# A change to a kernel

A Trainium2 kernel in raw Bass. Each change is traced through the code before it is run; then its result is given, and at the end why.

## The inputs

The reference program's inputs, by name, type and shape:

~~~text
x: float32 [8, 128, 256]
fside_S2_0: float32 [128]
ctx_2048: float32 [8, 128, 256]
L0_attn_Wq: float32 [256, 256]
L0_attn_Wk: float32 [256, 64]
L0_attn_Wv: float32 [256, 64]
L0_attn_Wo: float32 [256, 256]
L0_xattn_k: float32 [16, 256]
L0_ffn_w1: float32 [1024, 256]
L0_ffn_w2: float32 [1024, 256]
L0_ffn_w3: float32 [256, 1024]
~~~

## The kernel

This version passes the check below. Parts that the changes do not touch are left out, as marked.

~~~python
import concourse.bass as bass
import concourse.mybir as mybir
from contextlib import ExitStack
F32 = mybir.dt.float32
BF16 = mybir.dt.bfloat16
F16 = mybir.dt.float16
I8 = mybir.dt.int8
ALU = mybir.AluOpType
ACT = mybir.ActivationFunctionType
AX = mybir.AxisListType
P = 128
B = 8
C = 256
CK = C // P
NH, NKV, HD = 16, 4, 16
GRP = NH // NKV
QKW = (NH + NKV) * HD
QKVW = QKW + NKV * HD
PARTS = 6
NMR = 32
HP = P // 2
AUG = 7
STK = PARTS * HD + AUG
VC = 32
NV = 5
NRING = 4
NRAW = 4
HH = NH // 2
G, NI = 16, 8
U = 4
HB = B // 2
ROUNDS = 2 * G
NPAIR = ROUNDS // 2
SHARES = 4
NSLOT = 4
FF = 1024
FK = FF // P
QG = 64
QB = 127.0
LN_EPS = 1e-5
Q_EPS = 1e-5
X_LIFT, H_LIFT = 11, 8
T_COS, T_SIN, T_ID, T_MASK, T_AUG, T_SEL = 0, QKW, 2 * QKW, 2 * QKW + P, 2 * QKW + 2 * P, 2 * QKW + 2 * P + (NH + NKV) * AUG
T_END = T_SEL + HH
def at_step(stage, b, *which):
    if 0 <= b < B:
        stage(b, *which)
STATS_GROUPS = (slice(0, 1), slice(1, 2), slice(2, 4), slice(4, 6), slice(6, B))
def stats_group(b):
    return [n for n, seqs in enumerate(STATS_GROUPS) if seqs.start <= b < seqs.stop][0]
def decoder_layer(nc, x, x_t, ctx_g, skip, filt, wqkv, wo, w1t, w2t, w3t, table, out):
    with ExitStack() as stack:
        def sb(name, shape, dt=F32):
            return stack.enter_context(nc.sbuf_tensor(name, shape, dt))
        sems = {}
        def sem(name):
            if name not in sems:
                sems[name] = stack.enter_context(nc.semaphore(name))
            return sems[name]
# ... lines 60 to 112 left out
        sw = sb("sw", [P, 3])
        NX, NF = C // QG, FF // QG
# ... lines 115 to 134 left out
        hq = kv[:, :, :, :, :].rearrange("p (u v) m j i -> p u (v m j i)", u=2)
        ham = sb("ham", [P, 2, NF])
        hrc = sb("hrc", [P, 2, NF])
        hsc = sb("hsc", [P, 2, NF])
        hinv_up = sb("hinv_up", [P, 2])
        hinv = sb("hinv", [P, 2])
        htop = sb("htop", [P, 2])
        hrel = sb("hrel", [P, 2, NF])
        hout = sb("hout", [P, B])
# ... lines 144 to 146 left out
        hi8 = sb("hi8", [P, 2, FF], I8)
        hhi = sb("hhi", [P, 2, FK, P], F16)
        hlo = sb("hlo", [P, 2, FK, P], F16)
# ... lines 150 to 153 left out
        ring = stack.enter_context(nc.psum_tensor("ring", [P, NRING, 512], F32))
        duo = stack.enter_context(nc.psum_tensor("pq_pproj", [P, 2, 512], F32))
        pt = stack.enter_context(nc.psum_tensor("pt", [P, 512], F32))
        pacc = stack.enter_context(nc.psum_tensor("pacc", [P, 512], F32))
# ... lines 158 to 160 left out
        def qT(b):
            return turned[b % 3][:, 0:NH, :]
        def kT(b):
            return turned[b % 3][:, NH:, :]
        def turn_count(b):
            return 16 * ((b - 2) // 3 + 1)
        def split(t, n):
            return t.rearrange("p (g e) -> p g e", g=n)
        def repeat(t):
            return t[:, :].rearrange("p (o k) -> p o k", o=1).broadcast_to([P, GRP, P])
        def pair_bank(pair):
            return (pproj[:, :], duo[:, 0, :])[pair % 2]
        def hidden_banks(b):
            return (ring[:, 2, :], ring[:, 3, :]) if b == B - 1 else (duo[:, 0, :], pproj[:, :])
        def qkv_bank(b):
            return pacc if b in (1, 3, 5) else pproj
        def gate_banks(b):
            return duo if b == 0 else ring[:, 2:4, :]
        def down_bank(b):
            return pt if b == B - 2 else pacc
        def over(t, n):
            return t.rearrange("p (g o) -> p g o", o=1).broadcast_to([P, t.shape[1], n])
        @block.sync
        def _(sp):
            def load_turned(n, seqs):
                sp.dma_start(xT[:, :, seqs, :].rearrange("p k b t -> p k (b t)"),
                             x_t[:, seqs.start * P:seqs.stop * P].rearrange("(k p) n -> p k n", p=P)).then_inc(sem(f"xT_in{n}"), 16)
            sp.dma_start(wqkv_s[:, :, :], wqkv.rearrange("(k p) n -> p k n", p=P)).then_inc(sem("wqkv_in"), 16)
            sp.dma_start(xs[:, 0, :], x[0, :, :]).then_inc(sem("x_in0"), 16)
            load_turned(0, slice(0, 2))
            sp.dma_start(xs[:, 1, :], x[1, :, :]).then_inc(sem("x_in1"), 16)
            load_turned(1, slice(2, 4))
            sp.dma_start(xs[:, 2:4, :], x[2:4, :, :].rearrange("b p c -> p b c")).then_inc(sem("x_in2"), 16)
            load_turned(2, slice(4, B))
            sp.dma_start(xs[:, 4:B, :], x[4:B, :, :].rearrange("b p c -> p b c")).then_inc(sem("x_in3"), 16)
            sp.dma_start(wo_s[:, :, :], wo.rearrange("(k p) n -> p k n", p=P)).then_inc(sem("wo_in"), 16)
            sp.dma_start(skip_b[:, :], skip.rearrange("(o d) -> o d", o=1).broadcast_to([P, P])).then_inc(sem("skip_in"), 16)
            for half in range(2):
                sp.dma_start(cT[:, half, :, :, :].rearrange("p g m i -> p (g m i)"), ctx_g[:, half, :])\
                    .then_inc(sem(f"ctx_in{half}"), 16)
            for name, w, dst in (("w1_in", w1t, w1f), ("w2_in", w2t, w2f), ("w3_in", w3t, w3f)):
                sp.dma_start(dst[:, :, :], w.rearrange("(k p) n -> p k n", p=P)).then_inc(sem(name), 16)
            for u in range(U):
                sp.dma_start(toep[:, u, :], filt[u, :, :]).then_inc(sem(f"toep_in{u}"), 16)
            sp.wait_ge(sem("pads_ready"), 2)
            for b in range(2, B):
                sp.wait_ge(sem("k_hi_ready"), 2 * (b + 1))
                sp.wait_ge(sem("k_mid_ready"), b + 1)
                sp.wait_ge(sem("low_ready"), 2 * (b + 1))
                if b >= 3:
                    sp.wait_ge(sem("scoresT_ps"), 2 * (b - 2))
                sp.dma_start(turned[b % 3], qk[b % 2][:, :, :].rearrange("p h c -> p (h c)"), transpose=True)\
                    .then_inc(sem(f"qkT_in{b % 3}"), 16)
            for t in range(U, ROUNDS):
                sp.wait_ge(sem("conv_done"), t - U + 1)
                sp.dma_start(toep[:, t % U, :], filt[t % G, :, :]).then_inc(sem(f"toep_in{t % U}"), 16)
            for b in range(B):
                sp.wait_ge(sem("out_ready"), b + 1)
                sp.dma_start(out[b, :, :], res[:, b % 2, :]).then_inc(sem(f"out_stored{b % 2}"), 16)
            for u in range(2):
                sp.wait_ge(sem(f"out_stored{u}"), 16 * B // 2)
        @block.tensor
        def _(pe):
            mm, tr = nc.tensor.matmul, nc.tensor.transpose
            def weight_means():
                pe.wait_ge(sem("mean_c_ready"), 1)
                pe.wait_ge(sem("wqkv_in"), 16)
                for k in range(CK):
                    last = mm(ring[:, 0, 0:QKVW], mean_c[:, :], wqkv_s[:, k, :], start=(k == 0), stop=(k == CK - 1))
                last.then_inc(sem("wmean_ps"), 1)
            owner = []
            def pt_owner(name, value):
                owner[:] = [(name, value)]
            def pt_free(e):
                for name, value in owner:
                    e.wait_ge(sem(name), value)
            def qkv(b):
                if b in (0, 2, 4):
                    pe.wait_ge(sem(f"xT_in{b // 2}"), 16)
                if b == 0:
                    pe.wait_ge(sem("wqkv_ready"), 1)
                if b >= 2:
                    pe.wait_ge(sem("raw_ready"), b if b == B - 1 else b - 1)
                for k in range(CK):
                    last = mm(qkv_bank(b)[:, 0:QKVW], xT[:, k, b, :], wqkv_s[:, k, :], start=(k == 0), stop=(k == CK - 1))
                last.then_inc(sem("qkv_ps"), 1)
# ... lines 247 to 259 left out
            def t_k(b):
                u = b % 2
                pt_free(pe)
                for g in range(NKV):
                    last = tr(pt_bf[0:STK, g * P:(g + 1) * P], qk[u][:, NH + g, 0:STK], ident_bf[:, :])
                last.then_inc(sem("kT_ps"), 1)
                pt_owner("kT_ready", b + 1)
            def block_masks(r, weights, moving):
                for turn in range(2):
                    for n in range(2):
                        side = slice(n * HP, n * HP + HP)
                        bank = ring[side, 2 * r + (turn + n) % 2, :].rearrange("p (i k) -> p i k", i=GRP)
                        last = mm(bank[:, :, side], weights[side, side],
                                  moving[side, side].rearrange("p (o k) -> p o k", o=1).broadcast_to([HP, GRP, HP]),
                                  start=False, stop=True, tile_position=(n * HP, n * HP), skip_group_check=True)
                return last
# ... lines 276 to 294 left out
            def t_m(b, r):
                u = b % 2
                pe.wait_ge(sem("nm_ready"), 4 * b + 2 * (r + 1))
                pt_free(pe)
                tr(pt_bf[:, 0:P], nm_parts[:, u, r, :], ident_bf[:, :]).then_inc(sem("nmT_ps"), 1)
                pt_owner("nmT_ready", 2 * b + r + 1)
# ... lines 301 to 327 left out
            def t_p(b):
                pe.wait_ge(sem("pv_ready"), b + 1)
                if b == 0:
                    pe.wait_ge(sem("qT_ready1"), 2)
                else:
                    pe.wait_ge(sem("at_ready"), b)
                for i in range(GRP):
                    last = tr(duo[:, 0, i * P:(i + 1) * P], pv[:, b % 2, i, :], ident)
                last.then_inc(sem("pvT_ps"), 1)
            def t_a(b):
                u = b % 2
                pe.wait_ge(sem("at_ready"), b + 1)
                for k in range(CK):
                    last = tr(pacc[:, k * P:(k + 1) * P], at[:, u, k * P:(k + 1) * P], ident)
                last.then_inc(sem("atT_ps"), 1)
            def project(b):
                u = b % 2
                pe.wait_ge(sem("atT_ready"), b + 1)
                if b == 0:
                    pe.wait_ge(sem("wo_in"), 16)
                for k in range(CK):
                    last = mm(pacc[:, 0:C], atT[:, u, k, :], wo_s[:, k, :], start=(k == 0), stop=(k == CK - 1))
                last.then_inc(sem("proj_ps"), 1)
            def t_v(b):
                u = b % 2
                pe.wait_ge(sem("vn_ready"), b + 1)
                pt_free(pe)
                for k in range(CK):
                    last = tr(pt[:, k * P:(k + 1) * P], vn[:, u, k * P:(k + 1) * P], ident)
                last.then_inc(sem("vT_ps"), 1)
                pt_owner("vT_ready", b + 1)
# ... lines 359 to 371 left out
            def keep_warm(bank, n):
                for _ in range(n):
                    mm(bank, blank[:, 0:P], blank[:, :], start=True, stop=True)
# ... lines 375 to 443 left out
            def scale_means():
                pe.wait_ge(sem("asum_ready"), 3)
                pe.wait_ge(sem("ones_ready"), 1)
                pe.wait_ge(sem("x2_ready"), B)
                mm(pacc[:, 0:3], mean_ones[:, :], asum[:, :], start=True, stop=True).then_inc(sem("sw_ps"), 1)
            def t_xq(b):
                pe.wait_ge(sem("xq_ready"), b // 2 + 1)
                if b == 0:
                    pe.wait_ge(sem("vT_ready"), B)
                pt_free(pe)
                for k in range(CK):
                    last = mm(pt[:, k * P:(k + 1) * P], xq[:, b, k * P:(k + 1) * P], ident, is_transpose=True,
                              start=(k == 0), stop=(k == CK - 1))
                last.then_inc(sem("xqT_ps"), 1)
            def less_xhi(b):
                u = b % 2
                pe.wait_ge(sem("xhi_ready"), b + 1)
                mm(pt[:, 0:C], neg_ident_bf[:, :], xhi[:, u, :, :].rearrange("p k t -> p (k t)"), start=False, stop=True,
                   skip_group_check=True)\
                    .then_inc(sem("xlo_ps"), 1)
                pt_owner("xlo_ready", b + 1)
            def up(b, m):
                u = b % 2
                pe.wait_ge(sem("xlo_ready"), b + 1)
                if b == 0:
                    pe.wait_ge(sem("signs_ready"), 3)
                    if m == 0:
                        pe.wait_ge(sem("x3_ready"), 2)
                    else:
                        pe.wait_ge(sem("z_ready"), NPAIR - 1)
                elif b == 1 and m == 0:
                    pe.wait_ge(sem("z_ready"), NPAIR + 1)
                else:
                    pe.wait_ge(sem(("gate_ready", "hid_ready")[m]), b)
                w = (w1s, w2s)[m]
                for f in range(2):
                    n = 0
                    for part in (xhi, xlo):
                        for k in range(CK):
                            last = mm((gate_banks(b), ring)[m][:, f, :], part[:, u, k, :], w[:, k, f * 512:(f + 1) * 512],
                                      start=(n == 0), stop=(n == 2 * CK - 1))
                            n += 1
                last.then_inc(sem(("gate_ps", "up_ps")[m]), 1)
            def t_h(b):
                u = b % 2
                pe.wait_ge(sem("hq_ready"), b + 1)
                if b == B - 1:
                    pe.wait_ge(sem("gate_ready"), B)
                elif b >= 1:
                    pe.wait_ge(sem("hlo_ready"), 2 * b)
                else:
                    pe.wait_ge(sem("x3_ready"), B // 2)
                for k in range(FK):
                    bank = hidden_banks(b)[k // 4]
                    last = mm(bank[:, (k % 4) * P:(k % 4 + 1) * P], hq[:, u, k * P:(k + 1) * P], ident,
                              is_transpose=True, start=(k % 4 == 0), stop=(k % 4 == 3))
                    if k % 4 == 3:
                        last.then_inc(sem("hT_ps"), 1)
            def less_hhi(b):
                u = b % 2
                for j in range(2):
                    pe.wait_ge(sem("hhi_ready"), 2 * b + j + 1)
                    mm(hidden_banks(b)[j], neg_ident_bf[:, :], hhi[:, u, 4 * j:4 * j + 4, :].rearrange("p k t -> p (k t)"),
                       start=False, stop=True, skip_group_check=True).then_inc(sem("hlo_ps"), 1)
            def down(b):
                u = b % 2
                if b == B - 2:
                    pe.wait_ge(sem("xlo_ready"), B)
                elif b >= 1:
                    pe.wait_ge(sem("out_ready"), min(b, B - 2))
                for k in range(FK):
                    mm(down_bank(b)[:, 0:C], hhi[:, u, k, :], w3s[:, k, :], start=(k == 0), stop=False)
            def down_low(b):
                u = b % 2
                for k in range(FK):
                    if k % 4 == 0:
                        pe.wait_ge(sem("hlo_ready"), 2 * b + k // 4 + 1)
                    last = mm(down_bank(b)[:, 0:C], hlo[:, u, k, :], w3s[:, k, :], start=False, stop=(k == FK - 1))
                last.then_inc(sem("down_ps"), 1)
            pe.wait_ge(sem("neg_ready"), 1)
            for t in range(10, ROUNDS):
                conv(t)
                if t == G + 7:
                    scale_means()
                if t in (G + 4, G + 5):
                    t_o(2 * (t - G - 4))
                    t_o(2 * (t - G - 4) + 1)
            t_xq(0)
            less_xhi(0)
            pe.wait_ge(sem("sw_ready"), 2)
            for s in range(B + 2):
                at_step(up, s, 0)
                at_step(t_h, s - 2)
                at_step(up, s, 1)
                if s == 0:
# ... lines 539 to 546 left out
        def _(act):
            copy = nc.scalar.copy
            act.dma_start(tab[:, :], table).then_inc(sem("table_in"), 16)
            def e_qkv(b):
                u = b % 2
                act.wait_ge(sem("qkv_ps"), b + 1)
                if b >= NRAW:
                    act.wait_ge(sem("rot_ready"), b - NRAW + 1)
                    act.wait_ge(sem("vaug_ready"), b - NRAW + 1)
                act.wait_ge(sem("rs1_ready"), stats_group(b) + 1)
                nc.scalar.activation(raw[:, b % NRAW, :], qkv_bank(b)[:, 0:QKVW], ACT.Copy, scale=rs1[:, b:b + 1])\
                    .then_inc(sem("raw_ready"), 1)
            def hi_parts(b):
# ... lines 560 to 564 left out
                if b >= 4:
                    act.wait_ge(sem(f"qkT_in{(b - 2) % 3}"), turn_count(b - 2))
                q = split(rot[:, u, 0:NH * HD], NH)
                k = split(rot[:, u, NH * HD:QKW], NKV)
                dst = qk[u][:, 0:NH, 0:3 * HD].rearrange("p h (s d) -> p h s d", s=3)
                copy(dst, q.rearrange("p h (o d) -> p h o d", o=1).broadcast_to([P, NH, 3, HD])).then_inc(sem("hi_ready"), 1)
# ... lines 571 to 574 left out
            def mids(b):
                u = b % 2
                act.wait_ge(sem("rest_ready"), b + 1)
                q = split(rest[:, u, 0:NH * HD], NH)
                k = split(rest[:, u, NH * HD:QKW], NKV)
                dst = qk[u][:, 0:NH, 3 * HD:5 * HD].rearrange("p h (s d) -> p h s d", s=2)
                copy(dst, q.rearrange("p h (o d) -> p h o d", o=1).broadcast_to([P, NH, 2, HD]))\
                    .then_inc(sem("mid_ready"), 1)
                kd = qk[u][:, NH:NH + NKV, :]
                copy(kd[:, :, HD:2 * HD], k).then_inc(sem("mid_ready"), 1)
                copy(kd[:, :, 4 * HD:5 * HD], k).then_inc(sem("k_mid_ready"), 1)
            def e_k(b):
                u = b % 2
                act.wait_ge(sem("kT_ps"), b + 1)
                if b >= 2:
                    act.wait_ge(sem("scoresT_ps"), 2 * (b - 1))
                copy(kT(b)[0:STK, :, :].rearrange("p g t -> p (g t)"), pt_bf[0:STK, 0:NKV * P]).then_inc(sem("kT_ready"), 1)
            def e_m(b, r):
                u = b % 2
                act.wait_ge(sem("nmT_ps"), 2 * b + r + 1)
                if b >= 2:
                    act.wait_ge(sem("scoresT_ps"), 2 * (b - 2) + r + 1)
                copy(nmT[:, u, r, :], pt_bf[:, 0:P]).then_inc(sem("nmT_ready"), 1)
            def exps(b, r):
                u = b % 2
                act.wait_ge(sem("scoresT_ps"), 2 * b + r + 1)
                if b >= 2:
                    act.wait_ge(sem("values_ps"), b - 1)
                src = ring[:, 2 * r:2 * r + 2, :].rearrange("p g t -> p (g t)")
                nc.scalar.activation(pT[:, u, 8 * r:8 * r + 8, :].rearrange("p h t -> p (h t)"), src, ACT.Exp)\
                    .then_inc(sem("exp_done"), 1)
            def e_pv(b):
                act.wait_ge(sem("values_ps"), b + 1)
                if b >= 2:
                    act.wait_ge(sem("pvT_ps"), b - 1)
                copy(pv[:, b % 2, :, :].rearrange("p i t -> p (i t)"), pacc[:, :]).then_inc(sem("pv_ready"), 1)
            def e_a(b):
                u = b % 2
                act.wait_ge(sem("atT_ps"), b + 1)
                if b >= 2:
                    act.wait_ge(sem("proj_ps"), b - 1)
                copy(atT[:, u, :, :].rearrange("p k t -> p (k t)"), pacc[:, 0:C]).then_inc(sem("atT_ready"), 1)
            def e_v(b):
                act.wait_ge(sem("vT_ps"), b + 1)
                copy(vT[:, b // HB, :, b % HB::HB, :].rearrange("p g k i -> p k g i"),
                     pt[:, 0:C].rearrange("p (k g i) -> p k g i", k=CK, g=G)).then_inc(sem("vT_ready"), 1)
# ... lines 621 to 624 left out
            copy(mask_bf[:, :], tab[:, T_MASK:T_MASK + P]).then_inc(sem("consts_ready"), 1)
            copy(sel_bf[:, :, :], over(tab[:, T_SEL:T_SEL + HH], P)).then_inc(sem("consts_ready"), 1)
            e_qkv(0)
            e_qkv(1)
# ... lines 629 to 668 left out
            def e_xq(b):
                u = b % 2
                act.wait_ge(sem("xqT_ps"), b + 1)
                if b >= 2:
                    act.wait_ge(sem("up_ps"), b - 1)
                copy(xhi[:, u, :, :].rearrange("p k t -> p (k t)"), pt[:, 0:C]).then_inc(sem("xhi_ready"), 1)
            def silu(b):
                u = b % 2
                act.wait_ge(sem("gate_ps"), b + 1)
                if b == 0:
                    act.wait_ge(sem("sw_ready"), 2)
                if b >= 2:
                    act.wait_ge(sem("hid_ready"), b - 1)
                nc.scalar.activation(gate[:, u, :], gate_banks(b)[:, 0:2, :].rearrange("p g t -> p (g t)"), ACT.Silu,
                                     scale=sw[:, 0:1]).then_inc(sem("gate_ready"), 1)
            def round_h(b):
                u = b % 2
                act.wait_ge(sem("hscaled"), b + 1)
                if b >= 2:
                    act.wait_ge(sem("hq_ready"), b - 1)
                copy(hi8[:, u, :], hv[:, u, :]).then_inc(sem("hround_ready"), 1)
            def e_h(b, j):
                u = b % 2
                act.wait_ge(sem("hT_ps"), 2 * b + j + 1)
                if b >= 2:
                    act.wait_ge(sem("down_ps"), b - 1)
                src = hidden_banks(b)[j]
                copy(hhi[:, u, 4 * j:4 * j + 4, :].rearrange("p k t -> p (k t)"), src).then_inc(sem("hhi_ready"), 1)
            def low_x(b):
                u = b % 2
                act.wait_ge(sem("xlo_ps"), b + 1)
                copy(xlo[:, u, :, :].rearrange("p k t -> p (k t)"), pt[:, 0:C]).then_inc(sem("xlo_ready"), 1)
            def low_h(b, j):
                u = b % 2
                act.wait_ge(sem("hlo_ps"), 2 * b + j + 1)
                src = hidden_banks(b)[j]
                copy(hlo[:, u, 4 * j:4 * j + 4, :].rearrange("p k t -> p (k t)"), src).then_inc(sem("hlo_ready"), 1)
            def norm3(b):
                act.wait_ge(sem("nb3_ready"), b // HB + 1)
                nc.scalar.activation(x3n[:, b, :], xs[:, b, :], ACT.Identity, bias=nb3[:, b:b + 1], scale=rs3[:, b:b + 1])\
                    .then_inc(sem("x3n_ready"), 1)
            for b in range(HB):
                norm3(b)
            e_xq(0)
            low_x(0)
            for s in range(B + 2):
                at_step(silu, s)
                at_step(e_h, s - 2, 0)
                at_step(e_h, s - 2, 1)
                if s > 1 and s < B:
                    at_step(round_h, s - 1)
                at_step(e_xq, s + 1)
                at_step(low_h, s - 2, 0)
                at_step(low_h, s - 2, 1)
                at_step(low_x, s + 1)
                if s == 1:
                    round_h(0)
                if s in (2, 3):
                    norm3(2 * s)
                    norm3(2 * s + 1)
        @block.vector
        def _(v):
            V = nc.vector
            tt, ts = V.tensor_tensor, V.tensor_scalar
            def wait(name, value):
                v.wait_ge(sem(name), value)
            def stats1(b):
                wait(f"x_in{min(b, 2)}", 16)
                V.bn_stats(st1[:, b, :], xs[:, b, :]).then_inc(sem("st1_ready"), 1)
                wait("st1_ready", b + 1)
                V.bn_aggr(mv1[:, b, :], st1[:, b, :]).then_inc(sem("mv1_ready"), 1)
                wait("mv1_ready", b + 1)
                ts(ve1[:, b:b + 1], mv1[:, b, 1:2], LN_EPS, None, ALU.add).then_inc(sem("ve1_ready"), 1)
            def stats1_of(*seqs):
                wait("x_in2" if seqs[0] < 4 else "x_in3", 16)
                for b in seqs:
                    V.bn_stats(st1[:, b, :], xs[:, b, :]).then_inc(sem("st1_ready"), 1)
            def moments1(n):
                seqs = STATS_GROUPS[n]
                for b in range(seqs.start, seqs.stop):
                    wait("st1_ready", b + 1)
                    V.bn_aggr(mv1[:, b, :], st1[:, b, :]).then_inc(sem("mv1_ready"), 1)
                wait("mv1_ready", seqs.stop)
                ts(ve1[:, seqs], mv1[:, seqs, 1], LN_EPS, None, ALU.add).then_inc(sem("ve1_ready"), 1)
            def centre_weights():
                wait("wmean_ps", 1)
                tt(wqkv_s[:, :, :], wqkv_s[:, :, :],
                   ring[:, 0, 0:QKVW].rearrange("p (o n) -> p o n", o=1).broadcast_to([P, CK, QKVW]), ALU.subtract)\
                    .then_inc(sem("wqkv_ready"), 1)
            def first_cosines(b):
                wait("raw_ready", b + 1)
                if b:
                    wait("rot_ready", b)
                tt(rot_a[:, :], raw[:, b, 0:QKW], tab[:, T_COS:T_COS + QKW], ALU.mult).then_inc(sem("first_cos"), 1)
            def rope(b):
                u = b % 2
                if b < 2:
                    wait("first_cos", b + 1)
                else:
                    wait("cos_terms", b - 1)
                wait("sin_terms", 2 * (b + 1))
                if b >= 2:
                    wait("hi_ready", 2 * (b - 1))
                    wait("k_hi_ready", 2 * (b - 1))
                tt(rot[:, u, :], rot_a[:, :], rot_b[:, :], ALU.add).then_inc(sem("rot_ready"), 1)
            def rests(b):
                u = b % 2
                wait("hi_ready", 2 * (b + 1))
                tt(split(rest[:, u, :], NH + NKV), split(rot[:, u, :], NH + NKV), qk[u][:, :, 0:HD], ALU.subtract)\
                    .then_inc(sem("rest_ready"), 1)
            def lows(b):
                u = b % 2
                wait("mid_ready", 2 * (b + 1))
                r = split(rest[:, u, :], NH + NKV)
                tt(qk[u][:, 0:NH, 5 * HD:6 * HD], r[:, 0:NH, :], qk[u][:, 0:NH, 3 * HD:4 * HD], ALU.subtract)\
                    .then_inc(sem("low_ready"), 1)
                tt(qk[u][:, NH:NH + NKV, 2 * HD:3 * HD], r[:, NH:NH + NKV, :], qk[u][:, NH:NH + NKV, HD:2 * HD],
                   ALU.subtract).then_inc(sem("low_ready"), 1)
            def e_q(b, r):
                u = b % 2
                wait("qT_ps", 2 * b + r + 1)
                if b >= 2:
                    wait("scoresT_ps", 2 * (b - 1))
                V.tensor_copy(qT(b)[0:STK, 8 * r:8 * r + 8, :].rearrange("p h t -> p (h t)"), pq[0:STK, :])\
                    .then_inc(sem(f"qT_ready{r}"), 1)
            def maxima(b, r):
# ... lines 795 to 799 left out
                V.tensor_reduce(nmax[:, u, heads],
                                ring[:, 2 * r:2 * r + 2, :].rearrange("p g (i k) -> p (g i) k", i=GRP),
                                AX.X, ALU.max, negate=True).then_inc(sem("max_done"), 1)
                wait("max_done", 2 * b + r + 1)
                if b >= 2:
# ... lines 805 to 808 left out
                found = split(nmax[:, u, heads], 2)
                V.tensor_copy(groups[:, :, 0:GRP], found).then_inc(sem("nm_ready"), 1)
                wait("nm_ready", 4 * b + 2 * r + 1)
                tt(groups[:, :, GRP:2 * GRP], found, groups[:, :, 0:GRP], ALU.subtract).then_inc(sem("nm_ready"), 1)
            def normalise(b):
                u = b % 2
# ... lines 815 to 824 left out
            def residual2(b):
                u = b % 2
                wait("proj_ps", b + 1)
                tt(xs[:, b, :], pacc[:, 0:C], xs[:, b, :], ALU.add).then_inc(sem("x2_ready"), 1)
            def moments2(b):
                u = b % 2
                wait("x2_ready", b + 1)
                V.bn_stats(st2[:, u, :], xs[:, b, :]).then_inc(sem("st2_ready"), 1)
                wait("st2_ready", b + 1)
                V.bn_aggr(mv2[:, u, :], st2[:, u, :]).then_inc(sem("mv2_ready"), 1)
                wait("mv2_ready", b + 1)
                ts(ve2[:, u:u + 1], mv2[:, u, 1:2], LN_EPS, None, ALU.add).then_inc(sem("ve2_ready"), 1)
            def norm2(b):
                u = b % 2
                wait("rs2_ready", b + 1)
                if b >= 2:
                    wait("vT_ps", b - 1)
                ts(vn[:, u, :], xs[:, b, :], mv2[:, u, 0:1], rs2[:, u:u + 1], ALU.subtract, ALU.mult)\
                    .then_inc(sem("vn_ready"), 1)
            def skip_sums(half):
                wait("skv_ready", (half + 1) * HB)
                V.tensor_reduce(wsk[:, half, :, :], skc[:, half, :, :].rearrange("p m (g i) -> p m g i", i=NI),
                                AX.X, ALU.add).then_inc(sem("wsk_ready"), 1)
            def gate_and_sum(t, rounds=2):
                half, g = t // G, slice(t % G, t % G + rounds)
                n = rounds * CK * HB
                slot = t % NSLOT
                done = t // 2 + 1 + (t == ROUNDS - 1)
                wait("conv_done", t + rounds)
                zt = z[:, slot * CK * HB:slot * CK * HB + n, :, :]
                y = ring[:, slot:slot + rounds, :].rearrange("p r (m j i) -> p (r m) j i", j=NI, i=NI)
                ci = cT[:, half, g, :, :].rearrange("p g m (o i) -> p (g m) o i", o=1).broadcast_to([P, n, NI, NI])
                tt(zt, y, ci, ALU.mult).then_inc(sem("z_ready"), 1)
                wait("z_ready", done)
                chans = slice(g.start * NI, g.stop * NI)
                V.tensor_reduce(oT[:, half, :, chans].rearrange("p m (r j) -> p r m j", r=rounds),
                                zt.rearrange("p (r m) j i -> p r m j i", r=rounds), AX.X, ALU.add)\
                    .then_inc(sem("oT_ready"), 1)
# ... lines 863 to 892 left out
            for s in range(1, B):
# ... lines 894 to 901 left out
                at_step(rope, s + 3)
            ts(neg_ident_bf[:, :], ident, -1.0, None, ALU.mult).then_inc(sem("neg_ready"), 1)
            moments2(B - 3)
            normalise(B - 2)
# ... lines 906 to 919 left out
            def scale_factors():
                wait("sw_ps", 1)
                ts(sw[:, 0:2], pacc[:, 0:2], 2.0 ** -X_LIFT, None, ALU.mult).then_inc(sem("sw_ready"), 1)
                ts(sw[:, 2:3], pacc[:, 2:3], 2.0 ** -H_LIFT, None, ALU.mult).then_inc(sem("sw_ready"), 1)
            def residual3(pair):
                wait("conv_ps", 2 * (pair + 1))
                both = xs[:, 2 * pair:2 * pair + 2, :].rearrange("p b c -> p (b c)")
                tt(both, pair_bank(pair), both, ALU.add).then_inc(sem("x3_ready"), 1)
                wait("x3_ready", pair + 1)
                for b in (2 * pair, 2 * pair + 1):
                    V.bn_stats(st3[:, b, :], xs[:, b, :]).then_inc(sem("st3_ready"), 1)
            def moments3(half):
                for b in range(half * HB, half * HB + HB):
                    wait("st3_ready", b + 1)
                    V.bn_aggr(mv3[:, b, :], st3[:, b, :]).then_inc(sem("mv3_ready"), 1)
            def scales_x(pair):
                seqs = slice(2 * pair, 2 * pair + 2)
                def groups(t):
                    return t[:, seqs, :].rearrange("p b c -> p (b c)")
                wait("x3n_ready", seqs.stop)
                V.tensor_reduce(groups(xam), split(groups(x3n), 2 * NX), AX.X, ALU.max, apply_absolute_value=True)\
                    .then_inc(sem("x_amax"), 1)
                wait("x_amax", pair + 1)
                ts(groups(xsc), groups(xam), Q_EPS, 1.0 / QB, ALU.max, ALU.mult).then_inc(sem("x_sc"), 1)
                wait("x_sc", pair + 1)
                V.reciprocal(groups(xrc), groups(xsc)).then_inc(sem("x_rc"), 1)
                ts(groups(xsc_up), groups(xsc), 2.0 ** X_LIFT, None, ALU.mult).then_inc(sem("xsc_up_ready"), 1)
                wait("x_rc", pair + 1)
                tt(split(groups(xv), 2 * NX), split(groups(x3n), 2 * NX), over(groups(xrc), QG), ALU.mult)\
                    .then_inc(sem("xscaled"), 1)
            def dequant_x(pair):
                seqs = slice(2 * pair, 2 * pair + 2)
                def groups(t):
                    return t[:, seqs, :].rearrange("p b c -> p (b c)")
                wait("xscaled", pair + 1)
                wait("xsc_up_ready", pair + 1)
                V.scalar_tensor_tensor(split(groups(xq), 2 * NX), split(groups(xv), 2 * NX), -QB, over(groups(xsc_up), QG),
                                       ALU.max, ALU.mult).then_inc(sem("xq_ready"), 1)
            def scales(am, rc, sc, src, groups, name, b, eps):
                u = b % 2
                V.tensor_reduce(am[:, u, :], split(src[:, u, :], groups), AX.X, ALU.max, apply_absolute_value=True)\
                    .then_inc(sem(name + "_amax"), 1)
                wait(name + "_amax", b + 1)
                ts(sc[:, u, :], am[:, u, :], eps, 1.0 / QB, ALU.max, ALU.mult).then_inc(sem(name + "_sc"), 1)
                wait(name + "_sc", b + 1)
                V.reciprocal(rc[:, u, :], sc[:, u, :]).then_inc(sem(name + "_rc"), 1)
            def hidden(b):
                u = b % 2
                wait("up_ps", b + 1)
                wait("gate_ready", b + 1)
                if b >= 2:
                    wait("hscaled", b - 1)
                V.scalar_tensor_tensor(hid[:, u, :], ring[:, 0:2, :].rearrange("p g t -> p (g t)"), sw[:, 1:2],
                                       gate[:, u, :], ALU.mult, ALU.mult).then_inc(sem("hid_ready"), 1)
            def scales_h(b):
                u = b % 2
                wait("hid_ready", b + 1)
                scales(ham, hrc, hsc, hid, NF, "h", b, Q_EPS)
                V.tensor_reduce(htop[:, u:u + 1], hsc[:, u, :], AX.X, ALU.max).then_inc(sem("htop_ready"), 1)
                wait("h_rc", b + 1)
                V.tensor_reduce(hinv[:, u:u + 1], hrc[:, u, :], AX.X, ALU.min).then_inc(sem("hinv_ready"), 1)
            def scale_last():
                u = (B - 1) % 2
                wait("h_rc", B)
                tt(split(hi8[:, u, :], NF), split(hid[:, u, :], NF), over(hrc[:, u, :], QG), ALU.mult)\
                    .then_inc(sem("last_round"), 1)
            def dequant_h(b):
                u = b % 2
                if b == B - 1:
                    wait("last_round", 1)
                else:
                    wait("hround_ready", b + 1)
                wait("hrel_ready", b + 1)
                if b >= 2:
                    wait("hT_ps", 2 * (b - 1))
                V.scalar_tensor_tensor(split(hq[:, u, :], NF), split(hi8[:, u, :], NF), -QB, over(hrel[:, u, :], QG),
                                       ALU.max, ALU.mult).then_inc(sem("hq_ready"), 1)
            def result(b):
                u = b % 2
                wait("down_ps", b + 1)
                wait("hout_ready", b + 1)
                if b >= 2:
                    wait(f"out_stored{u}", 16 * (b // 2))
                V.scalar_tensor_tensor(res[:, u, :], down_bank(b)[:, 0:C], hout[:, b:b + 1], xs[:, b, :], ALU.mult, ALU.add)\
                    .then_inc(sem("out_ready"), 1)
            skip_sums(1)
            for t in range(14, ROUNDS - 2, 2):
                gate_and_sum(t)
                if t in (G + 2, G + 4):
                    residual3((t - G - 2) // 2)
                if t == G + 4:
                    moments3(0)
                if t == G + 6:
                    scale_factors()
                if t == G + 8:
                    scales_x(0)
                if t == G + 10:
                    dequant_x(0)
            gate_and_sum(ROUNDS - 2, 1)
            gate_and_sum(ROUNDS - 1, 1)
            for s in range(B + 3):
                if s != B:
                    at_step(result, s - 3)
                if s == HB:
                    scales_x(3)
                    dequant_x(3)
                at_step(hidden, s)
                if s == 1:
                    residual3(3)
                at_step(dequant_h, s - 1)
                if s == B:
                    result(s - 3)
                at_step(scales_h, s)
                if s == 0:
                    scales_x(1)
                    dequant_x(1)
                    residual3(2)
                if s == 1:
                    moments3(1)
                if s == 2:
                    scales_x(2)
                    dequant_x(2)
                if s == B - 1:
                    scale_last()
        @block.gpsimd
        def _(gp):
            Q = nc.gpsimd
            Q.memset(mean_c[:, :], 1.0 / C).then_inc(sem("mean_c_ready"), 1)
            Q.memset(half_neg[:, :], -0.5).then_inc(sem("half_ready"), 1)
            Q.memset(nm_parts[:, :, :, :], 1.0).then_inc(sem("nm_filled"), 1)
            Q.memset(ln_eps[:, :], LN_EPS).then_inc(sem("eps_ready"), 1)
            Q.memset(zero[:, :], 0.0).then_inc(sem("eps_ready"), 1)
            Q.memset(h_lift[:, :], 2.0 ** H_LIFT).then_inc(sem("eps_ready"), 1)
            Q.memset(mean_ones[:, :], 1.0 / (C * FF)).then_inc(sem("ones_ready"), 1)
            Q.memset(vaug[:, :, :, :], 0.0).then_inc(sem("vaug_ones"), 1)
            gp.wait_ge(sem("vaug_ones"), 1)
            Q.memset(vaug[:, :, :, HD:HD + 1], 1.0).then_inc(sem("vaug_ones"), 1)
            gp.wait_ge(sem("half_ready"), 1)
            def rsqrt1(n):
                gp.wait_ge(sem("ve1_ready"), n + 1)
                which = STATS_GROUPS[n]
                Q.tensor_tensor(rs1[:, which], ve1[:, which], half_neg[:, which], ALU.pow).then_inc(sem("rs1_ready"), 1)
            def v_copy(b):
                gp.wait_ge(sem("raw_ready"), b + 1)
                if b == 0:
                    gp.wait_ge(sem("vaug_ones"), 2)
                if b >= NV:
                    gp.wait_ge(sem("values_ps"), b - NV + 1)
                Q.tensor_copy(vaug[:, b % NV, :, 0:HD], split(raw[:, b % NRAW, QKW:QKVW], NKV)).then_inc(sem("vaug_ready"), 1)
            def terms(b):
                u = b % 2
# ... lines 1071 to 1075 left out
                if b >= 2:
                    Q.tensor_tensor(rot_a[:, :], raw[:, b % NRAW, 0:QKW], tab[:, T_COS:T_COS + QKW], ALU.mult)\
                        .then_inc(sem("cos_terms"), 1)
                rv = raw[:, b % NRAW, 0:QKW].rearrange("p (h s d) -> p h s d", s=2, d=HD // 2)
                tv = tab[:, T_SIN:T_SIN + QKW].rearrange("p (h s d) -> p h s d", s=2, d=HD // 2)
                ov = rot_b[:, :].rearrange("p (h s d) -> p h s d", s=2, d=HD // 2)
                for s in range(2):
                    Q.tensor_tensor(ov[:, :, s, :], rv[:, :, 1 - s, :], tv[:, :, s, :], ALU.mult)\
                        .then_inc(sem("sin_terms"), 1)
            def skip_sum(b):
                half, rows = b // HB, slice(b % HB, CK * HB, HB)
                def of(t):
                    return t[:, half, :, rows, :].rearrange("p g k i -> p k g i")
# ... lines 1089 to 1093 left out
                Q.tensor_tensor(mine, of(cT),
                                skip_b[:, :].rearrange("p (o g i) -> p o g i", o=1, g=G).broadcast_to([P, CK, G, NI]),
                                ALU.mult).then_inc(sem("skc_ready"), 1)
                gp.wait_ge(sem("vT_ready"), b + 1)
                gp.wait_ge(sem("skc_ready"), b + 1)
                Q.tensor_tensor(mine, mine, of(vT), ALU.mult).then_inc(sem("skv_ready"), 1)
            def rsqrt2(b):
                u = b % 2
                gp.wait_ge(sem("ve2_ready"), b + 1)
                if b >= 2:
                    gp.wait_ge(sem("vn_ready"), b - 1)
                Q.tensor_tensor(rs2[:, u:u + 1], ve2[:, u:u + 1], half_neg[:, 0:1], ALU.pow).then_inc(sem("rs2_ready"), 1)
            def products(t):
                shape = [P, CK * HB, NI, NI]
                gp.wait_ge(sem("vT_ready"), (t // G + 1) * HB)
                if t == 0:
                    gp.wait_ge(sem("qkv_ps"), B)
                if t >= NSLOT:
                    gp.wait_ge(sem("conv_done"), t - NSLOT + 1)
                vi = vT[:, t // G, t % G, :, :].rearrange("p m (o i) -> p m o i", o=1).broadcast_to(shape)
                cj = cT[:, t // G, t % G, :, :].rearrange("p m (j o) -> p m j o", o=1).broadcast_to(shape)
                Q.tensor_tensor(kv[:, t % NSLOT, :, :, :], vi, cj, ALU.mult).then_inc(sem("kv_ready"), 1)
            def skip_share(n):
                half, gs = n // SHARES, slice(n % SHARES * (G // SHARES), (n % SHARES + 1) * (G // SHARES))
                gp.wait_ge(sem("wsk_ready"), half + 1)
                chans = slice(gs.start * NI, gs.stop * NI)
                Q.tensor_tensor(skc[:, half, :, chans].rearrange("p m (g i) -> p m g i", i=NI),
                                cT[:, half, gs, :, :].rearrange("p g m i -> p m g i"),
                                wsk[:, half, :, gs].rearrange("p m (g o) -> p m g o", o=1)
                                .broadcast_to([P, CK * HB, G // SHARES, NI]), ALU.mult).then_inc(sem("skip_ready"), 1)
            for u in range(2):
                Q.memset(qk[u][:, :, STK:], 0.0).then_inc(sem("pads_ready"), 1)
# ... lines 1126 to 1167 left out
            def moments3(half):
                seqs = slice(half * HB, half * HB + HB)
                gp.wait_ge(sem("mv3_ready"), seqs.stop)
                Q.tensor_tensor(ve3[:, seqs], mv3[:, seqs, 1], ln_eps[:, :].broadcast_to([P, HB]), ALU.add)\
                    .then_inc(sem("ve3_ready"), 1)
                Q.tensor_tensor(nmean[:, seqs], zero[:, :].broadcast_to([P, HB]), mv3[:, seqs, 0], ALU.subtract)\
                    .then_inc(sem("nmean_ready"), 1)
                gp.wait_ge(sem("ve3_ready"), half + 1)
                Q.tensor_tensor(rs3[:, seqs], ve3[:, seqs], half_neg[:, seqs], ALU.pow).then_inc(sem("rs3_ready"), 1)
                gp.wait_ge(sem("rs3_ready"), half + 1)
                gp.wait_ge(sem("nmean_ready"), half + 1)
                Q.tensor_tensor(nb3[:, seqs], nmean[:, seqs], rs3[:, seqs], ALU.mult).then_inc(sem("nb3_ready"), 1)
            gp.wait_ge(sem("eps_ready"), 3)
            for t in range(14, ROUNDS):
                products(t)
                if t % 2 and t < 26:
                    skip_share((t - 15) // 2 + 2)
                if t == G + 10:
                    moments3(0)
            def scale_h(b):
                u = b % 2
                gp.wait_ge(sem("h_rc"), b + 1)
                if b >= 2:
                    gp.wait_ge(sem("hround_ready"), b - 1)
                Q.tensor_tensor(split(hv[:, u, :], NF), split(hid[:, u, :], NF), over(hrc[:, u, :], QG), ALU.mult)\
                    .then_inc(sem("hscaled"), 1)
            def relative_h(b):
                u = b % 2
                gp.wait_ge(sem("hinv_ready"), b + 1)
                gp.wait_ge(sem("htop_ready"), b + 1)
                if b >= 2:
                    gp.wait_ge(sem("hq_ready"), b - 1)
                Q.tensor_tensor(hinv_up[:, u:u + 1], hinv[:, u:u + 1], h_lift[:, :], ALU.mult).then_inc(sem("hinv_up_ready"), 1)
                gp.wait_ge(sem("hinv_up_ready"), b + 1)
                Q.tensor_tensor(hrel[:, u, :], hsc[:, u, :], hinv_up[:, u:u + 1].broadcast_to([P, NF]), ALU.mult)\
                    .then_inc(sem("hrel_ready"), 1)
                Q.tensor_tensor(hout[:, b:b + 1], htop[:, u:u + 1], sw[:, 2:3], ALU.mult).then_inc(sem("hout_ready"), 1)
            for s in range(B):
                if s < B - 1:
                    at_step(scale_h, s)
                at_step(relative_h, s)
                if s == 1:
                    moments3(1)
def _tables(np):
    half = HD // 2
    theta = (np.float32(1.0) / np.power(np.float32(10000.0), np.arange(half, dtype=np.float32) / np.float32(half))).astype(np.float32)
    freq = np.outer(np.arange(P, dtype=np.float32), theta).astype(np.float32)
    cos, sin = np.cos(freq).astype(np.float32), np.sin(freq).astype(np.float32)
    t = np.zeros((P, T_END), np.float32)
    for h in range(NH + NKV):
        f = np.float32(HD ** -0.5 if h < NH else 1.0)
        c = T_COS + h * HD
        t[:, c:c + half], t[:, c + half:c + HD] = cos * f, cos * f
        c = T_SIN + h * HD
        t[:, c:c + half], t[:, c + half:c + HD] = -sin * f, sin * f
    t[:, T_ID:T_ID + P] = np.eye(P, dtype=np.float32)
    pos = np.arange(P)
    t[:, T_MASK:T_MASK + P] = np.where(pos[None, :] > pos[:, None], np.float32(-2.0 ** 100), np.float32(0.0))
    def parts(a):
        out, rest = [], a.astype(np.float32)
        for _ in range(3):
            bits = rest.view(np.uint32)
            hi = ((bits + np.uint32(0x7FFF) + ((bits >> np.uint32(16)) & np.uint32(1))) & np.uint32(0xFFFF0000)).view(np.float32)
            out.append(hi)
            rest = (rest - hi).astype(np.float32)
        return out
    slopes = np.power(np.float32(2.0), -8.0 * np.arange(1, NH + 1, dtype=np.float32) / NH).astype(np.float32)
    centred = (pos - P // 2).astype(np.float32)
    aug = t[:, T_AUG:T_AUG + (NH + NKV) * AUG].reshape(P, NH + NKV, AUG)
    aug = np.zeros((P, NH + NKV, AUG), np.float32)
    for h in range(NH):
        aug[:, h, 0:3] = np.array([p[0] for p in parts(slopes[h:h + 1])], np.float32)
        aug[:, h, 3:6] = np.stack(parts(-slopes[h] * centred), axis=1)
    aug[:, NH:, 0:3] = centred[:, None, None]
    aug[:, NH:, 3:6] = 1.0
    aug[:P // 2, :NH, 6] = np.float32(-2.0 ** 100)
    aug[P // 2:, NH:, 6] = 1.0
    t[:, T_AUG:T_AUG + (NH + NKV) * AUG] = aug.reshape(P, -1)
    for r in range(2 * HH):
        t[r // HH * NMR + r % HH, T_SEL + r // HH * GRP + r % GRP] = 1.0
    return t
def kernel(x, fside_S2_0, ctx_2048, L0_attn_Wq, L0_attn_Wk, L0_attn_Wv, L0_attn_Wo, L0_xattn_k,
# ... lines 1250 to 1269 left out
    aps = {n: nc.dram_tensor(n, a.shape, F32, kind="ExternalInput").ap() for n, a in arrays.items()}
    out = nc.dram_tensor("out", (B, P, C), F32, kind="ExternalOutput").ap()
# ... lines 1272 to 1275 left out
~~~

## The check

Each version is built for the chip and then run in the instruction-level simulator with its race detector on. The run must end, and the outputs must be finite and agree with the reference within bounds. A version can fail by a data race, a semaphore race, a deadlock, NaN or inf, wrong values, a read of memory that it has not written, or a refusal by the build. The simulator fills memory that was never written with NaN and refuses most reads of bytes that still belong to an earlier tile. The race detector takes semaphore waits and drains, with what follows from them, as order. Queue order serves between TensorE's matmuls and transposes, except in the row-tile case below; on another engine it does not order a compute instruction's write after an earlier compute instruction's read, whatever the distance. It also counts as data races, when nothing orders them, two engines on one PSUM bank and 32-partition quadrant, reads included; two matmuls from different row tiles of one tiling mode into one bank and quadrant; and two Pool instructions in which different Q7 cores both read or both write the same 16 partitions, the cores being counted from each operand's start partition. A wait on an engine's compute instruction covers its earlier compute instructions. Most reads of SBUF or PSUM bytes last written under another tensor's name are refused, padding included.

## Change 1, to the kernel above

~~~diff
--- before.py
+++ after.py
@@ -494,6 +494,8 @@
                 else:
                     pe.wait_ge(sem("x3_ready"), B // 2)
                 for k in range(FK):
+                    if b == B - 1 and k == FK // 2:
+                        pe.wait_ge(sem("hq_ready"), B + 1)
                     bank = hidden_banks(b)[k // 4]
                     last = mm(bank[:, (k % 4) * P:(k % 4 + 1) * P], hq[:, u, k * P:(k + 1) * P], ident,
                               is_transpose=True, start=(k % 4 == 0), stop=(k % 4 == 3))
@@ -502,7 +504,10 @@
             def less_hhi(b):
                 u = b % 2
                 for j in range(2):
-                    pe.wait_ge(sem("hhi_ready"), 2 * b + j + 1)
+                    if b == B - 1 and j == 1:
+                        pe.wait_ge(sem("last_hi"), 1)
+                    else:
+                        pe.wait_ge(sem("hhi_ready"), 2 * b + j + 1)
                     mm(hidden_banks(b)[j], neg_ident_bf[:, :], hhi[:, u, 4 * j:4 * j + 4, :].rearrange("p k t -> p (k t)"),
                        start=False, stop=True, skip_group_check=True).then_inc(sem("hlo_ps"), 1)
             def down(b):
@@ -517,7 +522,10 @@
                 u = b % 2
                 for k in range(FK):
                     if k % 4 == 0:
-                        pe.wait_ge(sem("hlo_ready"), 2 * b + k // 4 + 1)
+                        if b == B - 1 and k:
+                            pe.wait_ge(sem("last_low"), 1)
+                        else:
+                            pe.wait_ge(sem("hlo_ready"), 2 * b + k // 4 + 1)
                     last = mm(down_bank(b)[:, 0:C], hlo[:, u, k, :], w3s[:, k, :], start=False, stop=(k == FK - 1))
                 last.then_inc(sem("down_ps"), 1)
             pe.wait_ge(sem("neg_ready"), 1)
@@ -714,12 +722,14 @@
             for s in range(B + 2):
                 at_step(silu, s)
                 at_step(e_h, s - 2, 0)
-                at_step(e_h, s - 2, 1)
-                if s > 1 and s < B:
+                if s != B + 1:
+                    at_step(e_h, s - 2, 1)
+                if s > 1 and s < B - 1:
                     at_step(round_h, s - 1)
                 at_step(e_xq, s + 1)
                 at_step(low_h, s - 2, 0)
-                at_step(low_h, s - 2, 1)
+                if s != B + 1:
+                    at_step(low_h, s - 2, 1)
                 at_step(low_x, s + 1)
                 if s == 1:
                     round_h(0)
@@ -978,22 +988,36 @@
                 V.tensor_reduce(htop[:, u:u + 1], hsc[:, u, :], AX.X, ALU.max).then_inc(sem("htop_ready"), 1)
                 wait("h_rc", b + 1)
                 V.tensor_reduce(hinv[:, u:u + 1], hrc[:, u, :], AX.X, ALU.min).then_inc(sem("hinv_ready"), 1)
-            def scale_last():
-                u = (B - 1) % 2
-                wait("h_rc", B)
+            def scale_last(b):
+                u = b % 2
+                wait("hinv_ready", b + 1)
+                ts(hrel[:, u, :], hsc[:, u, :], hinv[:, u:u + 1], 2.0 ** H_LIFT, ALU.mult, ALU.mult).then_inc(sem("last_rel"), 1)
+                wait("h_rc", b + 1)
                 tt(split(hi8[:, u, :], NF), split(hid[:, u, :], NF), over(hrc[:, u, :], QG), ALU.mult)\
                     .then_inc(sem("last_round"), 1)
             def dequant_h(b):
                 u = b % 2
-                if b == B - 1:
-                    wait("last_round", 1)
+                if b >= B - 2:
+                    wait("last_round", b - B + 3)
+                    wait("last_rel", b - B + 3)
                 else:
                     wait("hround_ready", b + 1)
-                wait("hrel_ready", b + 1)
+                    wait("hrel_ready", b + 1)
                 if b >= 2:
                     wait("hT_ps", 2 * (b - 1))
-                V.scalar_tensor_tensor(split(hq[:, u, :], NF), split(hi8[:, u, :], NF), -QB, over(hrel[:, u, :], QG),
-                                       ALU.max, ALU.mult).then_inc(sem("hq_ready"), 1)
+                pieces = 2 if b == B - 1 else 1
+                for n in range(pieces):
+                    cols = slice(n * FF // pieces, (n + 1) * FF // pieces)
+                    groups = slice(n * NF // pieces, (n + 1) * NF // pieces)
+                    V.scalar_tensor_tensor(split(hq[:, u, cols], NF // pieces), split(hi8[:, u, cols], NF // pieces), -QB,
+                                           over(hrel[:, u, groups], QG), ALU.max, ALU.mult).then_inc(sem("hq_ready"), 1)
+            def last_high():
+                wait("hT_ps", 2 * B)
+                wait("down_ps", B - 2)
+                V.tensor_copy(hhi[:, 1, 4:8, :].rearrange("p k t -> p (k t)"), hidden_banks(B - 1)[1]).then_inc(sem("last_hi"), 1)
+            def last_low():
+                wait("hlo_ps", 2 * B)
+                V.tensor_copy(hlo[:, 1, 4:8, :].rearrange("p k t -> p (k t)"), hidden_banks(B - 1)[1]).then_inc(sem("last_low"), 1)
             def result(b):
                 u = b % 2
                 wait("down_ps", b + 1)
@@ -1017,8 +1041,8 @@
                     dequant_x(0)
             gate_and_sum(ROUNDS - 2, 1)
             gate_and_sum(ROUNDS - 1, 1)
-            for s in range(B + 3):
-                if s != B:
+            for s in range(B):
+                if s < B - 1:
                     at_step(result, s - 3)
                 if s == HB:
                     scales_x(3)
@@ -1026,9 +1050,8 @@
                 at_step(hidden, s)
                 if s == 1:
                     residual3(3)
-                at_step(dequant_h, s - 1)
-                if s == B:
-                    result(s - 3)
+                if s < B - 1:
+                    at_step(dequant_h, s - 1)
                 at_step(scales_h, s)
                 if s == 0:
                     scales_x(1)
@@ -1039,8 +1062,17 @@
                 if s == 2:
                     scales_x(2)
                     dequant_x(2)
-                if s == B - 1:
-                    scale_last()
+                if s >= B - 2:
+                    scale_last(s)
+                if s == B - 2:
+                    result(s - 2)
+                    dequant_h(s)
+            dequant_h(B - 1)
+            result(B - 3)
+            last_high()
+            result(B - 2)
+            last_low()
+            result(B - 1)
         @block.gpsimd
         def _(gp):
             Q = nc.gpsimd
@@ -1202,10 +1234,16 @@
                 Q.tensor_tensor(hrel[:, u, :], hsc[:, u, :], hinv_up[:, u:u + 1].broadcast_to([P, NF]), ALU.mult)\
                     .then_inc(sem("hrel_ready"), 1)
                 Q.tensor_tensor(hout[:, b:b + 1], htop[:, u:u + 1], sw[:, 2:3], ALU.mult).then_inc(sem("hout_ready"), 1)
+            def out_scale(b):
+                u = b % 2
+                gp.wait_ge(sem("htop_ready"), b + 1)
+                Q.tensor_tensor(hout[:, b:b + 1], htop[:, u:u + 1], sw[:, 2:3], ALU.mult).then_inc(sem("hout_ready"), 1)
             for s in range(B):
-                if s < B - 1:
-                    at_step(scale_h, s)
-                at_step(relative_h, s)
+                if s < B - 2:
+                    scale_h(s)
+                    relative_h(s)
+                else:
+                    out_scale(s)
                 if s == 1:
                     moments3(1)
 def _tables(np):
~~~

### Trace

1. The diff, in order, with B = 8, FK = 8, NF = 16.
 - `t_h`: for b = 7 an added wait `hq_ready` >= 9 before k = 4 (bank `ring[:, 3, :]`).
 - `less_hhi`: for b = 7, j = 1, `last_hi` >= 1 replaces `hhi_ready` >= 16.
 - `down_low`: for b = 7, k = 4, `last_low` >= 1 replaces `hlo_ready` >= 16.
 - ScalarE loop: drops `e_h(7, 1)`, `low_h(7, 1)` and `round_h(6)`.
 - `scale_last(b)`: now for b = 6 and 7; writes `hrel[:, u, :]` on VectorE, then `hi8[:, u, :]`.
 - `dequant_h`: for b = 6, 7 waits on `last_round` and `last_rel`, no longer on `hrel_ready` or `hround_ready`; b = 7 in two pieces.
 - `last_high`, `last_low`: VectorE copies from `ring[:, 3, :]` into `hhi` and `hlo`, half 1.
 - VectorE loop: `range(B)`; results 4 to 7 are moved.
 - Pool: `scale_h` and `relative_h` for b = 0 to 5 only; `out_scale` for 6 and 7.

2. Does the `hq_ready` count fit? b = 0 to 6 give one each, so 7; the pieces of b = 7 give 8 and 9. `t_h(7)` waits `b + 1` = 8 for k = 0 to 3 and 9 from k = 4. The first piece covers columns 0:512, which are k = 0 to 3, and groups 0:8. The counts and columns agree.

3. Do the removed ScalarE parts leave a count short? `hhi_ready` reaches 14 for b = 0 to 6, then `e_h(7, 0)` makes 15, which `less_hhi(7)` wants at j = 0. `hlo_ready` likewise reaches 15, the value wanted at k = 0. `round_h(0)` runs at s = 1, and s = 2 to 6 give 1 to 5, so `hround_ready` reaches 6 and `dequant_h(5)` asks 6. `hscaled` reaches 6, and `hidden(7)` asks `b - 1` = 6. Nothing waits for a missing increment here.

4. Could the tail lock? VectorE: `dequant_h(7)`, `result(5)`, `last_high`, `result(6)`, `last_low`, `result(7)`. `last_high` needs `hT_ps` 16, from `t_h(7)`, which needs `hq_ready` 9 and `gate_ready` 8; both come earlier. `less_hhi(7)` at j = 1 needs `last_hi`, given before `result(6)`. `result(6)` needs `down_ps` 7. `down(7)` needs `out_ready` 6, given by `result(5)`. `last_low` needs `hlo_ps` 16, after `last_hi`. The order of the TensorE calls after `up(s, 1)` is left out (lines 539 to 546), but no circle shows in the printed waits.

5. Who else held `hi8[:, 0, :]` and `hrel[:, 0, :]` before `scale_last(6)`? `dequant_h(4)` read both on VectorE; queue order alone would not order the new writes. The wait `hinv_ready` >= 7 is on a later VectorE instruction, and a wait on an engine's compute instruction covers its earlier compute instructions. Pool's write of `hrel` for b = 4 precedes `dequant_h(4)` through `hrel_ready` 5. For b = 7, half 1, the same holds with `dequant_h(5)` and `hrel_ready` 6. These writes are ordered.

6. Are the new operands legal and the same in value? `ts(hrel, hsc, hinv[:, u:u + 1], 2.0 ** H_LIFT, ...)` has a [P, 1] scalar and an immediate, a form the Trainium skill describes for VectorE. The power of two multiplies exactly, so `hrel` matches `hsc * (hinv * 2^8)`. `last_high` reads one PSUM operand and writes fp16 in SBUF, so the rule that PSUM writes need 4-byte dtypes is not touched.

7. Do the new copies meet another user of bank 3? `last_high` waits `hT_ps` 16, so the transposes into bank 3 are complete; `less_hhi` writes it only after `last_hi`, and `last_low` reads after `hlo_ps` 16. ScalarE works on `ring[:, 2, :]` for j = 0. The destinations `hhi[:, 1, 4:8]` and `hlo[:, 1, 4:8]` were read by `down(5)` and `down_low(5)`, and `down_ps` >= 6 covers those.

8. Which orders went with the removed `wait("hrel_ready", b + 1)` for b = 6? Previously VectorE at s = 7 ran `dequant_h(6)` with `hrel_ready` 7 before `scales_h(7)`. That Pool instruction follows everything of `relative_h(5)`, so it covered the latter's reads of half 1: `hinv[:, 1]`, `hsc[:, 1, :]` and `htop[:, 1]`. Now the last `hrel_ready` VectorE takes is 6, in `dequant_h(5)` at s = 6.

9. Does 6 suffice for each read? `relative_h(5)` on Pool issues `hinv_up` (reads `hinv`), then `hrel` (reads `hsc`, increments `hrel_ready` to 6), then `Q.tensor_tensor(hout[:, b:b + 1], htop[:, u:u + 1], sw[:, 2:3], ALU.mult)` incrementing `hout_ready` to 6. The first two are covered by `hrel_ready` 6. The third, reading `htop[:, 1:2]`, comes after that increment and is not.

10. Does another wait reach that third instruction before `scales_h(7)` writes `htop[:, 1:2]`? VectorE after `dequant_h(5)`: `scales_h(6)`, `scale_last(6)` wait on VectorE's own semaphores. `result(4)` waits `down_ps` 5, `hout_ready` 5 and `out_stored0` 32; `hout_ready` 5 is `relative_h(4)`. `dequant_h(6)` waits `last_round` 1, `last_rel` 1, `hT_ps` 10. `hidden(7)` waits `up_ps` 8, `gate_ready` 8, `hscaled` 6. `hscaled` 6 is `scale_h(5)`, issued on Pool before `relative_h(5)`. `hout_ready` 6 is first awaited in `result(B - 3)`, after the loop.

11. Is there a path through another engine? `hout_ready` is waited on only in `result`. Pool's later instructions are `out_scale(6)` and `out_scale(7)`, whose only increment is `hout_ready` again. `up(7, ...)` waits `gate_ready`, `hid_ready` and `xlo_ready`; `silu(7)` waits `gate_ps` and `hid_ready`; `t_h(5)` needs `hq_ready` 6, which follows `hrel_ready` 6 only. None follows the `hout` instruction of b = 5. So `V.tensor_reduce(htop[:, u:u + 1], hsc[:, u, :], ...)` of `scales_h(7)` and Pool's read of the same column for b = 5 stand unordered.

12. Is half 0 equally open? `scales_h(6)` writes `htop[:, 0:1]`, read for b = 4. `hrel_ready` 6, taken by `dequant_h(5)` earlier at s = 6, is after the `hout` instruction of b = 4 on Pool. That closes half 0, leaving only column 1.

13. Forecast. The lost order in steps 8 to 11 holds on every schedule: a cross-engine write after read on `htop[:, 1:2]` with no chain of waits. In time the Pool read would normally land well before, so values would probably be right, but a detector that here counts only waits and drains, with what follows from them, reports it. No lock, count fault or illegal operand was found ahead of it. A data race is expected.

Verdict before the run: it fails with a data race (chance of passing: 5 in 100).

### Result

The version failed with a data race.

~~~text
RaceCondition: Single-core race (core 0)
WRITE(htop) without proper synchronization with prior op READ(htop) which is Pool instruction #147, but this WRITE is only synchronized with Pool instructions through #146.
Prior Instruction I-3167 :  PL TensorTensor out=[dt.float32@hout_set+5:[[8, 128], [1, 1]]] in=[dt.float32@htop_set+1:[[2, 128], [1, 1]], dt.float32@sw_set+2:[[3, 128], [1, 1]]] op=AluOpType.mult  update:S[hout_ready]++1
Current Instruction I-2817 : DVE TensorReduce out=[dt.float32@htop_set+1:[[2, 128], [1, 1]]] in=[dt.float32@hsc_set+16:[[32, 128], [1, 16]]] op=AluOpType.max axis=AxisListType.X  update:S[htop_ready]++1
~~~

## Trying a fix

Steps 8 to 11 found this fault: I-3167 is Pool's `hout` product for b = 5, I-2817 the `htop` reduction of `scales_h(7)`. Pool #147 lies past the synchronized #146. A repair must supply `hout_ready` >= 6 before that write; other `htop` reuses remain covered.

~~~diff
--- before.py
+++ after.py
@@ -986,4 +986,6 @@
                 wait("hid_ready", b + 1)
                 scales(ham, hrc, hsc, hid, NF, "h", b, Q_EPS)
+                if b == B - 1:
+                    wait("hout_ready", b - 1)
                 V.tensor_reduce(htop[:, u:u + 1], hsc[:, u, :], AX.X, ALU.max).then_inc(sem("htop_ready"), 1)
                 wait("h_rc", b + 1)
~~~

For b = 7 the wait is `hout_ready` >= 6, the increment of the reading instruction itself. `relative_h(5)` needs only `hinv_ready` 6, `htop_ready` 6 and `hq_ready` 4, all given by VectorE before `scales_h(7)`, so no circle arises. The remaining risk is a second fault in the rearranged tail, whose TensorE order is partly left out. The printed counts, banks and buffer reuses there agree, so a pass is likely. Chance of passing: 88 in 100.

The patched version passed the check.

The pass confirms that the wait orders the `htop` write and that it hid no second fault; nothing was run on a chip. It cures the race. VectorE may now wait there for Pool's product. The same wait in `hidden(7)` would also serve. The "must" before the patch is too strong: a separate `htop` column for sequence 7, used by its readers too, would remove the conflict without that wait. The forecast's "needs only" is false: `relative_h(5)` also awaits `hinv_up_ready` 6, and `scale_h(5)`, ahead of it on Pool, awaits `h_rc` 6 and `hround_ready` 4.

## Why change 1 failed

The deciding rule is the check's: a wait on an engine's compute instruction covers it and the compute instructions before it on that engine, not one issued after it. Before the change `dequant_h(6)` took `hrel_ready` 7, an increment of `relative_h(6)`, which Pool issues after all of `relative_h(5)`.

The Trainium skill's overview calls unsynchronised access by parallel engines a real hazard. Harm would be a wrong `hout` column for sequence 5.

The trace in hindsight. Steps 8 to 11 decided it. Step 12's closing of column 0 is consistent with the pass, since the patched version guards only b = 7. The pass also settles the doubts about deadlock, counts and operands in steps 2 to 7, as far as the check goes. Step 4 had left the TensorE call order open because those lines are left out.

To carry over. When a change drops a wait on another engine, list the reads and writes that the wait also covered, including those of instructions issued after the one whose semaphore is still awaited, and check that some other chain of waits orders each before the next conflicting access to the same bytes.
